# A change to a kernel

A Trainium2 kernel in Tile for eight cores. Each change is traced through the code before it is run; then its result is given, and at the end why.

## The inputs

From the reference program:

~~~python
kernel_name = 'mk_decoder_postln_d1_seqx_r4_9b294b'
~~~

The reference program's inputs, by name, type and shape, before any split over the cores:

~~~text
x: bfloat16 [4, 512, 256]
ctx_1024: bfloat16 [4, 512, 256]
mask_Bx1x1xS2_ff0: bfloat16 [4, 1, 1, 512]
L0_attn_Wq: bfloat16 [256, 256]
L0_attn_bq: bfloat16 [256]
L0_attn_Wk: bfloat16 [256, 256]
L0_attn_bk: bfloat16 [256]
L0_attn_Wv: bfloat16 [256, 256]
L0_attn_bv: bfloat16 [256]
L0_attn_Wg: bfloat16 [256, 1]
L0_attn_bg: bfloat16 [1]
L0_xattn_Wq: bfloat16 [256, 256]
L0_xattn_bq: bfloat16 [256]
L0_xattn_Wk: bfloat16 [256, 256]
L0_xattn_bk: bfloat16 [256]
L0_xattn_Wv: bfloat16 [256, 256]
L0_xattn_bv: bfloat16 [256]
L0_xattn_Wo: bfloat16 [256, 256]
L0_xattn_bo: bfloat16 [256]
L0_ffn_clip_x: bfloat16 [1]
L0_ffn_clip_down: bfloat16 [1]
L0_ffn_w_gate: bfloat16 [704, 256]
L0_ffn_w_up: bfloat16 [704, 256]
L0_ffn_w_down: bfloat16 [256, 704]
~~~

## The kernel

This version passes the check below. Lines that stand in the diff are not repeated here, as marked.

~~~python
import numpy as np
import ml_dtypes
import concourse.bass as bass
# ... lines 4 to 9 stand in the diff
OP = mybir.AluOpType
AX = mybir.AxisListType
# ... lines 12 to 22 stand in the diff
    return {
        "x": (("core_a", "core_b"), None, None),
        "ctx_1024": (("core_a", "core_b"), None, None),
        "mask_Bx1x1xS2_ff0": (("core_a", "core_b"), None, None, None),
        "L0_ffn_w_gate": (allax, None),
        "L0_ffn_w_up": (allax, None),
        "L0_ffn_w_down": (allax, None),
    }
def kernel(tc, ins, outs):
    nc = tc.nc
    out_flat = outs[0].flatten_outer_dims() if hasattr(outs[0], "flatten_outer_dims") else outs[0][:, :, :].flatten_outer_dims()
# ... lines 34 to 48 stand in the diff
        gath_d = ct([128, 8, 6, 32], BF, "gath_d")
# ... lines 50 to 92 stand in the diff
        nc.sync.dma_start(out=wu_g[:], in_=ins["L0_ffn_w_up"][:, :])
        wd_g = ct([32, FF], BF, "wdown_raw")
        nc.sync.dma_start(out=wd_g[:], in_=ins["L0_ffn_w_down"][:, :])
        nc.gpsimd.dma_start(out=bcol[:, 1:2], in_=ins["L0_ffn_clip_x"][:].unsqueeze(0).broadcast_to([128, 1]))
# ... lines 97 to 140 stand in the diff
            for t in range(4):
                p = ps.tile([128, 2, 128], BF, name=name + "_ps", tag="m")
                for k in range(2):
                    nc.tensor.transpose(p[:, k, :], src[:, t, k * 128 : (k + 1) * 128], identb[:])
                eng = engs[t % len(engs)]
                if eng is nc.scalar:
# ... lines 147 to 333 stand in the diff
            )
            p = ps.tile([128, 2, 128], BF, name="cT_ps", tag="m")
            for k in range(2):
                nc.tensor.transpose(p[:, k, :], cn[:, k * 128 : (k + 1) * 128], identb[:])
            cT = wp.tile([128, 2, 128], BF, name="cT")
            nc.vector.tensor_copy(out=cT[:], in_=p[:])
            p = psm("wo_ps")
            for k in range(2):
# ... lines 342 to 374 stand in the diff
            scl = wp.tile([npart, 1], F32, name=name + "_s")
            nc.vector.tensor_scalar(out=scl[:], in0=am[:], scalar1=1.0 / 127.0, scalar2=None, op0=OP.mult)
            inv = wp.tile([npart, 1], F32, name=name + "_i")
            nc.vector.reciprocal(inv[:], scl[:])
            t1 = wp.tile([npart, ncol], F32, name=name + "_t")
            nc.vector.tensor_scalar(out=t1[:], in0=raw[:], scalar1=inv[:], scalar2=127.0, op0=OP.mult, op1=OP.min)
            nc.vector.tensor_scalar(out=t1[:], in0=t1[:], scalar1=-128.0, scalar2=MAGIC, op0=OP.max, op1=OP.add)
            q = wp.tile([npart, ncol], BF, name=name + "_q")
            nc.vector.tensor_scalar(out=q[:], in0=t1[:], scalar1=MAGIC, scalar2=scl[:], op0=OP.subtract, op1=OP.mult)
            return q
        gsend = ct([128, 4, FR], BF, "gsend")
        dsend = ct([128, 6, 32], BF, "dsend")
        nc.gpsimd.memset(dsend[:], 0.0)
        gq = quant_w(wg_g, FR, D, "qg")
        uq = quant_w(wu_g, FR, D, "qu")
        dq = quant_w(wd_g, 32, FF, "qd")
        p = ps.tile([128, 4, FR], BF, name="wT_ps", tag="m")
        for n, q in enumerate((gq, uq)):
            for k in range(2):
                nc.tensor.transpose(p[:, 2 * n + k, :], q[:, k * 128 : (k + 1) * 128], identb[0:FR, 0:FR])
        nc.vector.tensor_copy(out=gsend[:], in_=p[:])
        p = ps.tile([128, 6, 32], BF, name="dT_ps", tag="m")
        for t in range(6):
            w = 128 if t < 5 else 64
            nc.tensor.transpose(p[0:w, t, :], dq[:, 128 * t : 128 * t + w], identb[0:32, 0:32])
        nc.vector.tensor_copy(out=dsend[:, 0:5, :], in_=p[:, 0:5, :])
        nc.vector.tensor_copy(out=dsend[0:64, 5, :], in_=p[0:64, 5, :])
        with tc.collective(replica_groups=GROUPS, shared_outs=[gath_gu[:], gath_d[:]], sems=2, stream="w") as cc:
            s0, s1 = cc.sems
            inc = cc.remote_dma_broadcast_einops(gath_gu[:], gsend[:], remote_sem=s0, repeat="R p a c -> S p a R c")
            inc1 = cc.remote_dma_broadcast_einops(gath_d[:], dsend[:], remote_sem=s1, repeat="R p a c -> S p R a c")
# ... lines 406 to 417 stand in the diff
            nc.vector.tensor_reduce(out=m[:], in_=mxcols, axis=AX.X, op=OP.max)
            p = ps.tile([1, 128], F32, name="gm_ps", tag="m")
            nc.tensor.transpose(p[:], m[:], identf[:])
            ms = ct([1, 1], F32, "gm_s" + str(which))
            nc.vector.tensor_reduce(out=ms[:], in_=p[:], axis=AX.X, op=OP.max)
            with tc.collective(replica_groups=GROUPS, shared_outs=[dst[:]], sems=1, stream=stream) as cc:
                (sem,) = cc.sems
                inc = cc.remote_dma_broadcast_einops(dst[:], ms[:], remote_sem=sem, repeat="R p f -> S p (R f)")
                cc.wait_inc(sem, inc, acquire=[dst[:]])
            p = ps.tile([128, 8], F32, name="gb_ps", tag="m")
            nc.tensor.matmul(p[:], lhsT=ones_row[:], rhs=dst[:], start=True, stop=True)
            gm = wp.tile([128, 1], F32, name="gm_g")
            nc.vector.tensor_reduce(out=gm[:], in_=p[:], axis=AX.X, op=OP.max)
            scl = ct([128, 1], F32, "gscl" + str(which))
            nc.vector.tensor_tensor(out=scl[:], in0=gm[:], in1=cl[:, which : which + 1], op=OP.mult)
            inv = ct([128, 1], F32, "ginv" + str(which))
            nc.vector.reciprocal(inv[:], scl[:])
            return scl, inv
        sx, ix = global_max(mx1[:], mx_all1, "m1", 0)
        nc.scalar.preload_act_table_set("silu_and_others")
        xt = ct([128, 2 * NQ], F32, "xq_t")
        xqT = ct([128, 2, NQ], BF, "xqT")
        nc.vector.tensor_scalar(out=xt[:], in0=x2T[:].rearrange("p k q -> p (k q)"), scalar1=ix[:], scalar2=127.0, op0=OP.mult, op1=OP.min)
        nc.vector.tensor_scalar(out=xt[:], in0=xt[:], scalar1=-128.0, scalar2=MAGIC, op0=OP.max, op1=OP.add)
        nc.vector.tensor_scalar(out=xqT[:].rearrange("p k q -> p (k q)"), in0=xt[:], scalar1=MAGIC, scalar2=None, op0=OP.subtract)
        hT = ct([128, 6, NQ], F32, "hT")
        mx2 = ct([128, 4], F32, "mx2")
        nc.vector.memset(mx2[:], 0.0)
        for uu in range(3):
            pg = ps.tile([128, 2, 2, NQ], F32, name="ffn_ps", tag="s")
            for n in range(2):
                for tt in range(2):
                    t = 2 * uu + tt
                    w = 128 if t < 5 else 64
                    for k in range(2):
                        nc.tensor.matmul(
                            pg[0:w, n, tt, :], lhsT=gath_gu[:, 2 * n + k, :, :].rearrange("p r c -> p (r c)")[:, 128 * t : 128 * t + w], rhs=xqT[:, k, :], start=(k == 0), stop=(k == 1)
                        )
            sil = wp.tile([128, 2, NQ], F32, name="sil")
            parts = [(128, slice(0, 2))] if uu < 2 else [(128, slice(0, 1)), (64, slice(1, 2))]
            for i, (np_, sl) in enumerate(parts):
                nc.scalar.activation(out=sil[0:np_, sl, :], in_=pg[0:np_, 0, sl, :], func=ACT.Silu, scale=sx[0:np_, :])
                hs = hT[0:np_, 2 * uu + sl.start : 2 * uu + sl.stop, :]
                nc.vector.scalar_tensor_tensor(
                    out=hs.rearrange("p a q -> p (a q)"), in0=pg[0:np_, 1, sl, :].rearrange("p a q -> p (a q)"), scalar=sx[0:np_, :],
                    in1=sil[0:np_, sl, :].rearrange("p a q -> p (a q)"), op0=OP.mult, op1=OP.mult,
                )
                nc.vector.tensor_reduce(out=mx2[0:np_, uu + i : uu + i + 1], in_=hs, axis=AX.XY, op=OP.max, apply_absolute_value=True)
        sh, ihv = global_max(mx2[:], mx_all2, "m2", 1)
        hq = ct([128, 6, NQ], BF, "hq")
        for uu in range(3):
            parts = [(128, 2 * uu, 2 * uu + 2)] if uu < 2 else [(128, 4, 5), (64, 5, 6)]
            for np_, lo, hi in parts:
                hv = hT[0:np_, lo:hi, :].rearrange("p a q -> p (a q)")
                nc.vector.tensor_scalar(out=hv, in0=hv, scalar1=ihv[0:np_, :], scalar2=127.0, op0=OP.mult, op1=OP.min)
                nc.vector.tensor_scalar(out=hv, in0=hv, scalar1=-128.0, scalar2=MAGIC, op0=OP.max, op1=OP.add)
                nc.vector.tensor_scalar(out=hq[0:np_, lo:hi, :].rearrange("p a q -> p (a q)"), in0=hv, scalar1=MAGIC, scalar2=None, op0=OP.subtract)
        yb = ct([128, 2, D], BF, "yb")
        for t in range(2):
            p = psm("dn_ps")
            for it in range(6):
                np_ = 128 if it < 5 else 64
                nc.tensor.matmul(
                    p[:, 0:D], lhsT=hq[0:np_, it, t * 128 : (t + 1) * 128], rhs=gath_d[0:np_, :, it, :],
                    start=(it == 0), stop=(it == 5),
# ... lines 483 to 489 stand in the diff
                cc.wait_inc(sem, inc, acquire=[fin[:, t, :, :]])
            eng = nc.sync if t == 0 else nc.scalar
            eng.dma_start(out=out_flat.rearrange("(r t p) d -> t p r d", t=2, p=128)[t], in_=fin[:, t, :, :])
~~~

## The check

Each version is built for the chip and then run in the instruction-level simulator with its race detector on. The run must end, and the outputs must be finite and agree with the reference within bounds. A version can fail by a data race, a semaphore race, a deadlock, NaN or inf, wrong values, a read of memory that it has not written, or a refusal by the build. The simulator fills memory that was never written with NaN and refuses most reads of bytes that still belong to an earlier tile. Tile gives a tile its slot at its first write; tiles of one tag take their slots in the order in which the code first writes them, while other ready work may be reordered; a deadlock over slots is found when the kernel is built.

## Change 1, to the kernel above

~~~diff
--- before.py
+++ after.py
@@ -4,6 +4,7 @@
 import concourse.tile as tile
 from concourse import mybir
 F32 = mybir.dt.float32
+F16 = mybir.dt.float16
 BF = mybir.dt.bfloat16
 I32 = mybir.dt.int32
 ACT = mybir.ActivationFunctionType
@@ -12,11 +13,11 @@
 S = 512
 D = 256
 H = 16
-DH = 16
 NQ = 256
 FF = 704
 FR = 88
 MAGIC = 12582912.0
+LN510 = float(np.log(510.0))
 GROUPS = [list(range(8))]
 def input_shard_spec():
     allax = ("core_a", "core_b", "hbm")
@@ -34,15 +35,21 @@
     ident_np = np.eye(128, dtype=np.float32)
     identb_d = nc.inline_tensor(ident_np.astype(ml_dtypes.bfloat16), name="ident_bf")
     identf_d = nc.inline_tensor(ident_np, name="ident_f32")
-    sgn_np = np.stack([np.full((128, 1), -256.0, np.float32), np.full((128, 1), 256.0, np.float32)])
-    sgn_d = nc.inline_tensor(sgn_np, name="half_shift")
+    par = (np.arange(128) // 16) % 2
+    cst_d = nc.inline_tensor(np.stack([1.0 - par, par, np.full(128, 1e-5), np.zeros(128)], 1).astype(np.float32), name="cst")
+    dist = np.zeros((2, 128, 4, NQ), np.float32)
+    for hf in range(2):
+        j = np.arange(128)[:, None, None] + 128 * np.arange(4)[None, :, None]
+        i = np.arange(NQ)[None, None, :] + hf * NQ
+        dist[hf] = 2.0 - np.abs(i - j)
+    dist_d = nc.inline_tensor(dist.reshape(2, 128, 4 * NQ).astype(np.float16), name="dist")
     with (
         tc.sbuf_pool(name="const", bufs=1) as cp,
         tc.sbuf_pool(name="work", bufs=2) as wp,
-        tc.sbuf_pool(name="probs", bufs=4) as pp,
+        tc.sbuf_pool(name="probs", bufs=8) as pp,
         tc.psum_pool(name="ps", bufs=2) as ps,
     ):
-        nc.scalar.preload_act_table_set("exp_and_others")
+        nc.scalar.preload_act_table_set("natural_log_exp_and_others")
         def ct(shape, dt, name):
             return cp.tile(shape, dt, name=name)
         gath_gu = ct([128, 4, 8, FR], BF, "gath_gu")
@@ -50,43 +57,46 @@
         mx_all1 = ct([1, 8], F32, "mx_all1")
         mx_all2 = ct([1, 8], F32, "mx_all2")
         fin = ct([128, 2, 8, 256], BF, "fin")
-        half = nc.sync.partition_id() % 2
-        own_off = half * 256
-        oth_off = (1 - half) * 256
-        x_d = ins["x"]
         xa = ct([128, 4, D], BF, "xa")
-        nc.sync.dma_start(out=xa[:, 0:2, :], in_=x_d[0, bass.ds(own_off, 256), :].rearrange("(t p) d -> p t d", p=128))
-        nc.sync.dma_start(out=xa[:, 2:4, :], in_=x_d[0, bass.ds(oth_off, 256), :].rearrange("(t p) d -> p t d", p=128))
+        nc.sync.dma_start(out=xa[:], in_=ins["x"][0].rearrange("(t p) d -> p t d", p=128))
         identb = ct([128, 128], BF, "identb")
         nc.scalar.dma_start(out=identb[:], in_=identb_d[:, :])
         def load_w(name, eng):
             t = ct([128, 2, D], BF, name + "_raw")
             eng.dma_start(out=t[:], in_=ins[name][:, :].rearrange("(k p) n -> p k n", p=128))
             return t
-        wk1 = load_w("L0_attn_Wk", nc.scalar)
+        wk1 = load_w("L0_attn_Wk", nc.sync)
         wq1 = load_w("L0_attn_Wq", nc.scalar)
-        wg = ct([128, 2, 1], BF, "wg")
-        nc.gpsimd.dma_start(out=wg[:], in_=ins["L0_attn_Wg"][:, :].rearrange("(k p) n -> p k n", p=128))
-        brow = ct([1, 4, D], BF, "brow")
-        for n, nm in enumerate(["L0_attn_bq", "L0_attn_bk", "L0_xattn_bq", "L0_xattn_bk"]):
-            nc.gpsimd.dma_start(out=brow[:, n, :], in_=ins[nm][:].unsqueeze(0))
-        wv1 = load_w("L0_attn_Wv", nc.sync)
+        rows1 = ct([3, D], BF, "rows1")
+        nc.gpsimd.dma_start(out=rows1[0:1, :], in_=ins["L0_attn_bk"][:].unsqueeze(0))
+        nc.gpsimd.dma_start(out=rows1[1:2, :], in_=ins["L0_attn_bq"][:].unsqueeze(0))
+        nc.gpsimd.dma_start(out=rows1[2:3, :], in_=ins["L0_attn_Wg"][:, :].rearrange("p n -> n p"))
         bcol = ct([128, 4], BF, "bcol")
         nc.gpsimd.dma_start(out=bcol[:, 0:1], in_=ins["L0_attn_bg"][:].unsqueeze(0).broadcast_to([128, 1]))
-        sgn = ct([128, 1], F32, "sgn")
-        nc.sync.dma_start(out=sgn[:], in_=sgn_d[bass.ds(half, 1), :, :].rearrange("a p n -> (a p) n"))
+        cst = ct([128, 4], F32, "cst")
+        nc.sync.dma_start(out=cst[:], in_=cst_d[:, :])
+        wv1 = load_w("L0_attn_Wv", nc.scalar)
+        dsti = ct([128, 4, NQ], F16, "dsti")
+        half = nc.sync.partition_id() % 2
+        nc.sync.dma_start(out=dsti[:].rearrange("p k q -> p (k q)"), in_=dist_d[bass.ds(half, 1), :, :].rearrange("a p n -> (a p) n"))
         ca = ct([128, 4, D], BF, "ca")
         nc.sync.dma_start(out=ca[:], in_=ins["ctx_1024"][0].rearrange("(t p) d -> p t d", p=128))
-        wk2 = load_w("L0_xattn_Wk", nc.scalar)
+        wk2 = load_w("L0_xattn_Wk", nc.sync)
         wv2 = load_w("L0_xattn_Wv", nc.sync)
-        wq2 = load_w("L0_xattn_Wq", nc.scalar)
+        wq2 = load_w("L0_xattn_Wq", nc.sync)
         wo2 = load_w("L0_xattn_Wo", nc.sync)
         bv1b = ct([128, D], BF, "bv1b")
         nc.gpsimd.dma_start(out=bv1b[:], in_=ins["L0_attn_bv"][:].unsqueeze(0).broadcast_to([128, D]))
+        rows2 = ct([3, D], BF, "rows2")
+        nc.gpsimd.dma_start(out=rows2[0:1, :], in_=ins["L0_xattn_bk"][:].unsqueeze(0))
+        nc.gpsimd.dma_start(out=rows2[1:2, :], in_=ins["L0_xattn_bq"][:].unsqueeze(0))
+        nc.gpsimd.dma_start(out=rows2[2:3, :], in_=ins["L0_xattn_bv"][:].unsqueeze(0))
+        mrow = ct([128, 4], BF, "mrow")
+        nc.gpsimd.dma_start(
+            out=mrow[:], in_=ins["mask_Bx1x1xS2_ff0"][0, 0, 0, :].rearrange("(k p) -> p k", p=128), allow_slow_non_contiguous=True
+        )
         bob = ct([128, D], BF, "bob")
         nc.gpsimd.dma_start(out=bob[:], in_=ins["L0_xattn_bo"][:].unsqueeze(0).broadcast_to([128, D]))
-        bv2c = ct([128, 2], BF, "bv2c")
-        nc.gpsimd.dma_start(out=bv2c[:], in_=ins["L0_xattn_bv"][:].rearrange("(k p) -> p k", p=128), allow_slow_non_contiguous=True)
         wg_g = ct([FR, D], BF, "wgate_raw")
         nc.sync.dma_start(out=wg_g[:], in_=ins["L0_ffn_w_gate"][:, :])
         wu_g = ct([FR, D], BF, "wup_raw")
@@ -97,44 +107,14 @@
         nc.gpsimd.dma_start(out=bcol[:, 2:3], in_=ins["L0_ffn_clip_down"][:].unsqueeze(0).broadcast_to([128, 1]))
         identf = ct([128, 128], F32, "identf")
         nc.sync.dma_start(out=identf[:], in_=identf_d[:, :])
-        mrow = ct([128, 4], BF, "mrow")
-        nc.gpsimd.dma_start(
-            out=mrow[:], in_=ins["mask_Bx1x1xS2_ff0"][0, 0, 0, :].rearrange("(k p) -> p k", p=128), allow_slow_non_contiguous=True
-        )
-        wpad = {}
-        for nm in ("wk1", "wq1", "wk2", "wq2"):
-            wpad[nm] = ct([128, 2, H, 32], BF, nm + "_pad")
-            nc.gpsimd.memset(wpad[nm][:], 0.0)
-        bpad = ct([1, 4, H, 32], BF, "bpad")
-        nc.gpsimd.memset(bpad[:], 0.0)
-        one1 = ct([1, 1], BF, "one1")
-        nc.vector.memset(one1[:], 1.0)
+        even, odd, eps = cst[:, 0:1], cst[:, 1:2], cst[:, 2:3]
+        pe_off = (nc.tensor.partition_id() % 2) * NQ
+        pool_off = (nc.gpsimd.partition_id() % 2) * 2
         ones_row = ct([1, 128], F32, "ones_row")
         nc.vector.memset(ones_row[:], 1.0)
         v1 = ct([128, 4, H, 17], BF, "v1")
-        nc.gpsimd.memset(v1[:], 1.0)
+        nc.vector.memset(v1[:, :, :, 16], 1.0)
         v2 = ct([128, 4, H, 17], BF, "v2")
-        def pad_copy(eng, nm, raw):
-            eng.tensor_copy(
-                out=wpad[nm][:, :, :, 0:16].rearrange("p k h d -> p (k h) d"),
-                in_=raw[:].rearrange("p k (h d) -> p (k h) d", d=16),
-            )
-        pad_copy(nc.vector, "wk1", wk1)
-        pad_copy(nc.vector, "wq1", wq1)
-        nc.vector.tensor_copy(
-            out=bpad[:, :, :, 0:16].rearrange("p k h d -> p (k h) d"),
-            in_=brow[:].rearrange("p k (h d) -> p (k h) d", d=16),
-        )
-        wgb = ct([128, 2, 128], BF, "wgb")
-        nc.vector.tensor_copy(out=wgb[:], in_=wg[:].broadcast_to([128, 2, 128]))
-        b_half = ct([128, 1], F32, "b_half")
-        nc.vector.tensor_scalar(out=b_half[:], in0=bcol[:, 0:1], scalar1=0.5, scalar2=None, op0=OP.mult)
-        nij = ct([128, 4, NQ], F32, "nij")
-        for hf in range(2):
-            nc.gpsimd.iota(
-                nij[:, 2 * hf : 2 * hf + 2, :], pattern=[[-128, 2], [1, NQ]], base=0, channel_multiplier=-1,
-                allow_small_or_imprecise_dtypes=True,
-            )
         def psm(name):
             return ps.tile([128, 512], F32, name=name, tag="m")
         def transpose_tokens(src, dstT, name, engs):
@@ -147,187 +127,196 @@
                     nc.scalar.copy(out=dstT[:, :, t * 128 : (t + 1) * 128], in_=p[:])
                 else:
                     eng.tensor_copy(out=dstT[:, :, t * 128 : (t + 1) * 128], in_=p[:])
+        def bias_cols(rows, name):
+            p = ps.tile([128, 2, 3], F32, name=name + "_ps", tag="o")
+            for k in range(2):
+                nc.tensor.matmul(p[:, k, :], lhsT=rows[:, k * 128 : (k + 1) * 128], rhs=identb[0:3, 0:3], start=True, stop=True)
+            return p
+        def q_bias(bcols, col, name):
+            t = ct([128, 2, 2], F32, name)
+            nc.vector.tensor_scalar(out=t[:, 0, :], in0=bcols[:, :, col], scalar1=even, scalar2=None, op0=OP.mult)
+            nc.vector.tensor_scalar(out=t[:, 1, :], in0=bcols[:, :, col], scalar1=odd, scalar2=None, op0=OP.mult)
+            return t
+        def proj_K(dst, w, srcT, bcols, name, engs):
+            for g in range(2):
+                p = psm(name + "_ps")
+                for k in range(2):
+                    nc.tensor.matmul(p[:], lhsT=w[:, k, g * 128 : (g + 1) * 128], rhs=srcT[:, k, :], start=(k == 0), stop=(k == 1))
+                if engs[g] is nc.scalar:
+                    nc.scalar.activation(out=dst[:, g, :], in_=p[:], func=ACT.Identity, bias=bcols[:, g, 0:1], scale=1.0)
+                else:
+                    nc.vector.tensor_scalar(out=dst[:, g, :], in0=p[:], scalar1=bcols[:, g, 0:1], scalar2=None, op0=OP.add)
+        def proj_V(dst, w, srcT, name, engs, kscale=None):
+            for tp in range(2):
+                p = psm(name + "_ps")
+                for t in range(2):
+                    for k in range(2):
+                        nc.tensor.matmul(
+                            p[:, t * D : (t + 1) * D], lhsT=srcT[:, k, (2 * tp + t) * 128 : (2 * tp + t + 1) * 128], rhs=w[:, k, :], start=(k == 0), stop=(k == 1)
+                        )
+                if kscale is None:
+                    src = p[:].rearrange("p (a d) -> p a d", d=16)
+                    dd = dst[:, 2 * tp : 2 * tp + 2, :, 0:16].rearrange("p t h d -> p (t h) d")
+                    if engs[tp] is nc.scalar:
+                        nc.scalar.copy(out=dd, in_=src)
+                    else:
+                        nc.vector.tensor_copy(out=dd, in_=src)
+                else:
+                    for t in range(2):
+                        nc.vector.tensor_scalar(
+                            out=dst[:, 2 * tp + t, :, 0:16], in0=p[:, t * D : (t + 1) * D].rearrange("p (h d) -> p h d", d=16),
+                            scalar1=kscale[:, 2 * tp + t : 2 * tp + t + 1], scalar2=None, op0=OP.mult,
+                        )
         xT = ct([128, 2, S], BF, "xT")
         transpose_tokens(xa, xT, "xT", [nc.vector, nc.scalar])
-        bias_c = ct([128, 4, 4], F32, "bias_c")
-        pb = ps.tile([128, 4, 4], F32, name="pb", tag="m")
-        for n in range(4):
-            for g in range(4):
-                nc.tensor.matmul(
-                    pb[:, n, g : g + 1], lhsT=bpad[:, n, 4 * g : 4 * g + 4, :].rearrange("p a b -> p (a b)"), rhs=one1[:], start=True, stop=True
-                )
-        nc.vector.tensor_copy(out=bias_c[:], in_=pb[:])
+        pb1 = bias_cols(rows1, "b1")
+        bc1 = ct([128, 2, 3], F32, "bc1")
+        nc.vector.tensor_copy(out=bc1[:], in_=pb1[:])
+        wgb = ct([128, 2, 128], BF, "wgb")
+        nc.vector.tensor_copy(out=wgb[:], in_=pb1[:, :, 2:3].broadcast_to([128, 2, 128]))
+        qb1 = q_bias(bc1, 1, "qb1")
+        k1T = ct([128, 2, S], BF, "k1T")
+        q1x = ct([128, 2, 2, NQ], BF, "q1x")
+        proj_K(k1T, wk1, xT, bc1, "k1", [nc.scalar, nc.vector])
+        for g in range(2):
+            p = psm("q1_ps")
+            for k in range(2):
+                nc.tensor.matmul(p[:, 0:NQ], lhsT=wq1[:, k, g * 128 : (g + 1) * 128], rhs=xT[:, k, bass.ds(pe_off, NQ)], start=(k == 0), stop=(k == 1))
+            nc.scalar.activation(out=q1x[:, g, 0, :], in_=p[:, 0:NQ], func=ACT.Identity, bias=qb1[:, 0, g : g + 1], scale=even)
+            nc.vector.tensor_scalar(out=q1x[:, g, 1, :], in0=p[:, 0:NQ], scalar1=odd, scalar2=qb1[:, 1, g : g + 1], op0=OP.mult, op1=OP.add)
         pz = psm("pz")
         for k in range(2):
-            nc.tensor.matmul(pz[:, 0:NQ], lhsT=wgb[:, k, :], rhs=xT[:, k, 0:NQ], start=(k == 0), stop=(k == 1))
+            nc.tensor.matmul(pz[:, 0:NQ], lhsT=wgb[:, k, :], rhs=xT[:, k, bass.ds(pe_off, NQ)], start=(k == 0), stop=(k == 1))
         for t in range(4):
             for k in range(2):
                 nc.tensor.matmul(
-                    pz[:, NQ + t : NQ + t + 1], lhsT=xT[:, k, t * 128 : (t + 1) * 128], rhs=wg[:, k, :], start=(k == 0), stop=(k == 1)
+                    pz[:, NQ + t : NQ + t + 1], lhsT=xT[:, k, t * 128 : (t + 1) * 128], rhs=wgb[:, k, 0:1], start=(k == 0), stop=(k == 1)
                 )
-        th = ct([128, NQ + 4], F32, "th")
-        nc.scalar.activation(out=th[:], in_=pz[:, 0 : NQ + 4], func=ACT.Tanh, bias=b_half[:], scale=0.5)
-        LN510 = float(np.log(510.0))
+        bgf = ct([128, 1], F32, "bgf")
+        nc.vector.tensor_copy(out=bgf[:], in_=bcol[:, 0:1])
+        ea = ct([128, NQ + 4], F32, "ea")
+        u = ct([128, NQ + 4], F32, "u")
+        z = ct([128, NQ + 4], F32, "z")
+        nc.vector.tensor_scalar(out=ea[:], in0=pz[:, 0 : NQ + 4], scalar1=bgf[:], scalar2=60.0, op0=OP.add, op1=OP.min)
+        nc.scalar.activation(out=ea[:], in_=ea[:], func=ACT.Exp)
+        nc.vector.tensor_scalar(out=ea[:], in0=ea[:], scalar1=1.0, scalar2=None, op0=OP.add)
+        nc.vector.reciprocal(u[:], ea[:])
         wrow = ct([128, NQ], F32, "wrow")
-        lnb = ct([128, 1], F32, "lnb")
-        nc.vector.memset(lnb[:], 0.5 * LN510)
-        nc.scalar.activation(out=wrow[:], in_=th[:, 0:NQ], func=ACT.Exp, bias=lnb[:], scale=-0.5 * LN510)
-        emask = ct([128, 4], F32, "emask")
-        nc.scalar.activation(out=emask[:], in_=mrow[:], func=ACT.Exp, scale=-1e9)
-        def proj_T(dst, wp_t, srcT, ncols, bias_idx, name, engs):
-            for g in range(4):
-                p = psm(name + "_ps")
-                for k in range(2):
-                    nc.tensor.matmul(
-                        p[:, 0:ncols],
-                        lhsT=wp_t[:, k, 4 * g : 4 * g + 4, :].rearrange("p a b -> p (a b)"),
-                        rhs=srcT[:, k, 0:ncols],
-                        start=(k == 0),
-                        stop=(k == 1),
-                    )
-                eng = engs[g % len(engs)]
-                if eng is nc.scalar:
-                    nc.scalar.activation(out=dst[:, g, 0:ncols], in_=p[:, 0:ncols], func=ACT.Identity, bias=bias_c[:, bias_idx, g : g + 1], scale=1.0)
-                else:
-                    eng.tensor_scalar(out=dst[:, g, 0:ncols], in0=p[:, 0:ncols], scalar1=bias_c[:, bias_idx, g : g + 1], scalar2=None, op0=OP.add)
-        def proj_V(dst, w, srcT, name, engs, kscale=None):
-            for t in range(4):
-                p = psm(name + "_ps")
-                for k in range(2):
-                    nc.tensor.matmul(p[:, 0:D], lhsT=srcT[:, k, t * 128 : (t + 1) * 128], rhs=w[:, k, :], start=(k == 0), stop=(k == 1))
-                eng = engs[t % len(engs)]
-                src = p[:, 0:D].rearrange("p (h d) -> p h d", d=16)
-                if kscale is not None:
-                    eng.tensor_scalar(out=dst[:, t, :, 0:16], in0=src, scalar1=kscale[:, t : t + 1], scalar2=None, op0=OP.mult)
-                elif eng is nc.scalar:
-                    nc.scalar.copy(out=dst[:, t, :, 0:16], in_=src)
-                else:
-                    eng.tensor_copy(out=dst[:, t, :, 0:16], in_=src)
-        k1T = ct([128, 4, S], BF, "k1T")
-        q1T = ct([128, 4, NQ], BF, "q1T")
-        proj_T(k1T, wpad["wk1"], xT, S, 1, "k1", [nc.scalar, nc.vector])
-        proj_T(q1T, wpad["wq1"], xT, NQ, 0, "q1", [nc.vector, nc.scalar])
+        nc.scalar.activation(out=wrow[:], in_=u[:, 0:NQ], func=ACT.Exp, scale=LN510)
+        nc.vector.tensor_scalar(out=z[:], in0=u[:], scalar1=-1.0, scalar2=1.0, op0=OP.mult, op1=OP.add)
+        zj1 = ct([128, 4], F32, "zj1")
+        nc.vector.tensor_scalar(out=zj1[:], in0=z[:, NQ : NQ + 4], scalar1=1.0, scalar2=None, op0=OP.add)
+        ub = ct([128, NQ], BF, "ub")
+        zb = ct([128, NQ], BF, "zb")
+        nc.gpsimd.tensor_copy(out=ub[:], in_=u[:, 0:NQ])
+        nc.gpsimd.tensor_copy(out=zb[:], in_=z[:, 0:NQ])
         pen = ct([128, 2, 4, 128], BF, "pen")
-        u = ct([128, NQ], F32, "u")
-        z = ct([128, NQ], F32, "z")
-        w2 = ct([128, NQ], F32, "w2")
-        zj = ct([128, 4], F32, "zj")
-        nc.vector.tensor_scalar(out=zj[:], in0=th[:, NQ : NQ + 4], scalar1=0.5, scalar2=0.5, op0=OP.mult, op1=OP.add)
-        nc.vector.tensor_scalar(out=u[:], in0=th[:, 0:NQ], scalar1=-0.5, scalar2=0.5, op0=OP.mult, op1=OP.add)
-        nc.vector.tensor_scalar(out=z[:], in0=th[:, 0:NQ], scalar1=0.5, scalar2=0.5, op0=OP.mult, op1=OP.add)
-        nc.vector.tensor_scalar(out=w2[:], in0=wrow[:], scalar1=2.0, scalar2=None, op0=OP.add)
-        nabs = ct([128, 4, NQ], F32, "nabs")
-        nc.scalar.activation(out=nabs[:, 0:2, :], in_=nij[:, 0:2, :], func=ACT.Abs)
-        nc.scalar.activation(out=nabs[:, 2:4, :], in_=nij[:, 2:4, :], func=ACT.Abs, bias=sgn[:], scale=1.0)
-        def penalty(t):
+        pA = ct([128, 4, NQ], BF, "pA")
+        pB = ct([128, 4, NQ], BF, "pB")
+        def pen_relu():
+            for kt in range(4):
+                nc.vector.tensor_scalar(out=pA[:, kt, :], in0=u[:, 0:NQ], scalar1=z[:, NQ + kt : NQ + kt + 1], scalar2=0.0, op0=OP.subtract, op1=OP.max)
+                nc.vector.tensor_scalar(out=pB[:, kt, :], in0=z[:, 0:NQ], scalar1=zj1[:, kt : kt + 1], scalar2=-1.0, op0=OP.subtract, op1=OP.max)
+        def penalty(t, eng):
             q = slice(t * 128, (t + 1) * 128)
-            ub = u[:, q].unsqueeze(1).broadcast_to([128, 4, 128])
-            zb = z[:, q].unsqueeze(1).broadcast_to([128, 4, 128])
-            wb = w2[:, q].unsqueeze(1).broadcast_to([128, 4, 128])
-            zjb = zj[:].unsqueeze(2).broadcast_to([128, 4, 128])
-            a1 = wp.tile([128, 4, 128], F32, name="a1")
-            a2 = wp.tile([128, 4, 128], F32, name="a2")
-            sc = wp.tile([128, 4, 128], F32, name="sc")
-            nc.gpsimd.tensor_tensor(out=a1[:], in0=ub, in1=zjb, op=OP.subtract)
-            nc.gpsimd.tensor_tensor(out=a2[:], in0=ub, in1=zjb, op=OP.add)
-            nc.vector.tensor_tensor(out=sc[:], in0=wb, in1=nabs[:, :, q], op=OP.subtract)
-            nc.vector.scalar_tensor_tensor(out=a1[:], in0=a1[:], scalar=0.0, in1=ub, op0=OP.max, op1=OP.mult)
-            nc.vector.scalar_tensor_tensor(out=a2[:], in0=a2[:], scalar=1.0, in1=zb, op0=OP.min, op1=OP.mult)
-            nc.vector.tensor_tensor(out=a1[:], in0=a1[:], in1=a2[:], op=OP.add)
-            nc.vector.scalar_tensor_tensor(out=a1[:], in0=sc[:], scalar=1.0, in1=a1[:], op0=OP.min, op1=OP.mult)
-            nc.vector.tensor_scalar(out=pen[:, t, :, :], in0=a1[:], scalar1=1e-32, scalar2=None, op0=OP.max)
-        def attn_tile(kT, qT, v, t, name, with_pen, mcol=None):
+            sc = wp.tile([128, 4, 128], F32, name="pen_sc")
+            scb = wp.tile([128, 4, 128], BF, name="pen_scb")
+            nc.gpsimd.tensor_tensor(out=sc[:], in0=dsti[:, :, q], in1=wrow[:, q].unsqueeze(1).broadcast_to([128, 4, 128]), op=OP.add)
+            nc.gpsimd.tensor_scalar(out=scb[:], in0=sc[:], scalar1=1.0, scalar2=1e-32, op0=OP.min, op1=OP.max)
+            eng.tensor_tensor(out=pA[:, :, q], in0=pA[:, :, q], in1=ub[:, q].unsqueeze(1).broadcast_to([128, 4, 128]), op=OP.mult)
+            eng.tensor_tensor(out=pB[:, :, q], in0=pB[:, :, q], in1=zb[:, q].unsqueeze(1).broadcast_to([128, 4, 128]), op=OP.mult)
+            eng.tensor_tensor(out=pA[:, :, q], in0=pA[:, :, q], in1=pB[:, :, q], op=OP.subtract)
+            eng.tensor_tensor(out=pA[:, :, q], in0=pA[:, :, q], in1=scb[:], op=OP.mult)
+            nc.vector.tensor_scalar(out=pen[:, t, :, :], in0=pA[:, :, q], scalar1=1e-32, scalar2=None, op0=OP.max)
+        def attn_tile(kT, qx, v, t, name, with_pen):
             O = ps.tile([128, H, 17], F32, name=name + "_O", tag="o")
-            for unit in range(8):
-                g, jj = unit // 2, 2 * (unit % 2)
-                sc = ps.tile([128, 2, 4, 128], F32, name=name + "_S", tag="s")
-                for a in range(2):
-                    r = slice(32 * (jj + a), 32 * (jj + a) + 16)
-                    for kt in range(4):
-                        nc.tensor.matmul(
-                            sc[:, a, kt, :],
-                            lhsT=kT[r, g, kt * 128 : (kt + 1) * 128],
-                            rhs=qT[r, g, t * 128 : (t + 1) * 128],
-                            start=True,
-                            stop=True,
+            for g in range(2):
+                for pp2 in range(2):
+                    Ps = []
+                    for kh in range(2):
+                        sc = ps.tile([128, 2, 2, 2, 128], F32, name=name + "_S", tag="s")
+                        for kt in range(2):
+                            for a in range(2):
+                                r = slice(32 * (2 * pp2 + a), 32 * (2 * pp2 + a) + 32)
+                                nc.tensor.matmul(
+                                    sc[:, a, :, kt, :],
+                                    lhsT=kT[r, g, (2 * kh + kt) * 128 : (2 * kh + kt + 1) * 128],
+                                    rhs=qx[r, g, :, t * 128 : (t + 1) * 128],
+                                    start=True,
+                                    stop=True,
+                                )
+                        P = pp.tile([128, 4, 2, 128], BF, name=name + "_P", tag="P")
+                        nc.scalar.activation(
+                            out=P[:].rearrange("p h k q -> p (h k q)"), in_=sc[:].rearrange("p a b k q -> p (a b k q)"), func=ACT.Exp, scale=0.25
                         )
-                P = pp.tile([128, 2, 4, 128], BF, name=name + "_P", tag="P")
-                nc.scalar.activation(out=P[:], in_=sc[:], func=ACT.Exp, scale=0.25)
-                if with_pen:
-                    P2 = pp.tile([128, 2, 4, 128], BF, name=name + "_P2", tag="P2")
-                    nc.vector.tensor_tensor(
-                        out=P2[:].rearrange("p a k q -> p a (k q)"),
-                        in0=P[:].rearrange("p a k q -> p a (k q)"),
-                        in1=pen[:, t, :, :].rearrange("p k q -> p (k q)").unsqueeze(1).broadcast_to([128, 2, 512]),
-                        op=OP.mult,
-                    )
-                    P = P2
-                for a in range(2):
-                    h = g * 4 + jj + a
-                    for kt in range(4):
-                        nc.tensor.matmul(O[:, h, :], lhsT=P[:, a, kt, :], rhs=v[:, kt, h, :], start=(kt == 0), stop=(kt == 3))
+                        if with_pen:
+                            nc.vector.tensor_tensor(
+                                out=P[:].rearrange("p h k q -> p h (k q)"),
+                                in0=P[:].rearrange("p h k q -> p h (k q)"),
+                                in1=pen[:, t, 2 * kh : 2 * kh + 2, :].rearrange("p k q -> p (k q)").unsqueeze(1).broadcast_to([128, 4, 256]),
+                                op=OP.mult,
+                            )
+                        Ps.append(P)
+                    for hh in range(4):
+                        h = 8 * g + 4 * pp2 + hh
+                        for kt in range(4):
+                            nc.tensor.matmul(O[:, h, :], lhsT=Ps[kt // 2][:, hh, kt % 2, :], rhs=v[:, kt, h, :], start=(kt == 0), stop=(kt == 3))
             return O
-        def normalize(O, name):
+        def normalize(O):
             rc = wp.tile([128, H], F32, name="rc")
             nc.vector.reciprocal(rc[:], O[:, :, 16])
             return rc
-        def layernorm(r, outs_, name):
+        def ln_stats(r):
             st = wp.tile([128, 6], F32, name="st")
             nc.vector.bn_stats(out=st[:], in_=r)
             mv = wp.tile([128, 2], F32, name="mv")
             nc.vector.bn_aggr(out=mv[:], in_=st[:])
-            ve = wp.tile([128, 1], F32, name="ve")
-            nc.vector.tensor_scalar(out=ve[:], in0=mv[:, 1:2], scalar1=1e-5, scalar2=None, op0=OP.add)
-            y = wp.tile([128, 1], F32, name="y")
-            ih = wp.tile([128, 1], I32, name="ih")
-            nc.vector.tensor_scalar(out=ih[:], in0=ve[:].bitcast(I32), scalar1=1, scalar2=None, op0=OP.logical_shift_right)
-            nc.vector.tensor_scalar(out=y[:].bitcast(I32), in0=ih[:], scalar1=-1.0, scalar2=1597463007.0, op0=OP.mult, op1=OP.add)
-            b = wp.tile([128, 1], F32, name="b")
-            for _ in range(3):
-                nc.vector.scalar_tensor_tensor(out=b[:], in0=y[:], scalar=ve[:], in1=y[:], op0=OP.mult, op1=OP.mult)
-                nc.vector.tensor_scalar(out=b[:], in0=b[:], scalar1=-0.5, scalar2=1.5, op0=OP.mult, op1=OP.add)
-                nc.vector.tensor_tensor(out=y[:], in0=y[:], in1=b[:], op=OP.mult)
-            for o in outs_:
-                nc.vector.tensor_scalar(out=o, in0=r, scalar1=mv[:, 0:1], scalar2=y[:], op0=OP.subtract, op1=OP.mult)
+            y = wp.tile([128, 2], F32, name="y")
+            nc.scalar.activation(out=y[:, 0:1], in_=mv[:, 1:2], func=ACT.Ln, bias=eps, scale=1.0)
+            nc.scalar.activation(out=y[:, 1:2], in_=y[:, 0:1], func=ACT.Exp, scale=-0.5)
+            return mv[:, 0:1], y[:, 1:2]
+        def ln_apply(eng, o, r, mean, rstd):
+            eng.tensor_scalar(out=o, in0=r, scalar1=mean, scalar2=rstd, op0=OP.subtract, op1=OP.mult)
         xb = ct([128, 2, D], F32, "xb")
         x1 = ct([128, 2, D], F32, "x1")
         x1b = ct([128, 2, D], BF, "x1b")
         x1r = ct([128, 2, D], F32, "x1r")
         x1T = ct([128, 2, NQ], BF, "x1T")
-        q2T = ct([128, 4, NQ], BF, "q2T")
+        q2x = ct([128, 2, 2, NQ], BF, "q2x")
         cbias = ct([128, D], F32, "cbias")
         def post_self(O, t):
-            rc = normalize(O, "s")
+            rc = normalize(O)
             r = wp.tile([128, D], F32, name="r1")
             nc.vector.tensor_tensor(
                 out=r[:].rearrange("p (h d) -> p h d", d=16), in0=O[:, :, 0:16], in1=rc[:].unsqueeze(2).broadcast_to([128, H, 16]), op=OP.mult
             )
             nc.vector.tensor_tensor(out=r[:], in0=r[:], in1=xb[:, t, :], op=OP.add)
-            layernorm(r[:], [x1b[:, t, :], x1[:, t, :]], "ln1")
+            mean, rstd = ln_stats(r[:])
+            ln_apply(nc.vector, x1b[:, t, :], r[:], mean, rstd)
+            ln_apply(nc.gpsimd, x1[:, t, :], r[:], mean, rstd)
             p = ps.tile([128, 2, 128], BF, name="x1T_ps", tag="m")
             for k in range(2):
                 nc.tensor.transpose(p[:, k, :], x1b[:, t, k * 128 : (k + 1) * 128], identb[:])
             nc.vector.tensor_copy(out=x1T[:, :, t * 128 : (t + 1) * 128], in_=p[:])
-            p = ps.tile([128, 4, 128], F32, name="q2_ps", tag="m")
-            for g in range(4):
+            p = ps.tile([128, 2, 128], F32, name="q2_ps", tag="m")
+            for g in range(2):
                 for k in range(2):
                     nc.tensor.matmul(
-                        p[:, g, :],
-                        lhsT=wpad["wq2"][:, k, 4 * g : 4 * g + 4, :].rearrange("p a b -> p (a b)"),
-                        rhs=x1T[:, k, t * 128 : (t + 1) * 128],
-                        start=(k == 0),
-                        stop=(k == 1),
+                        p[:, g, :], lhsT=wq2[:, k, g * 128 : (g + 1) * 128], rhs=x1T[:, k, t * 128 : (t + 1) * 128], start=(k == 0), stop=(k == 1)
                     )
-            nc.vector.tensor_tensor(
-                out=q2T[:, :, t * 128 : (t + 1) * 128], in0=p[:], in1=bias_c[:, 2, :].unsqueeze(2).broadcast_to([128, 4, 128]), op=OP.add
-            )
+            for b, m in enumerate((even, odd)):
+                nc.vector.scalar_tensor_tensor(
+                    out=q2x[:, :, b, t * 128 : (t + 1) * 128], in0=p[:], scalar=m, in1=qb2[:, b, :].unsqueeze(2).broadcast_to([128, 2, 128]),
+                    op0=OP.mult, op1=OP.add,
+                )
+        def resid(t):
             nc.gpsimd.tensor_tensor(out=x1r[:, t, :], in0=x1[:, t, :], in1=cbias[:], op=OP.add)
         x2 = ct([128, 2, D], F32, "x2")
         x2b = ct([128, 2, D], BF, "x2b")
         x2T = ct([128, 2, NQ], BF, "x2T")
         mx1 = ct([128, 2], F32, "mx1")
         def post_cross(O, t):
-            rc = normalize(O, "c")
+            rc = normalize(O)
             cn = wp.tile([128, D], BF, name="cn")
             nc.vector.tensor_tensor(
                 out=cn[:].rearrange("p (h d) -> p h d", d=16), in0=O[:, :, 0:16], in1=rc[:].unsqueeze(2).broadcast_to([128, H, 16]), op=OP.mult
@@ -342,33 +331,44 @@
                 nc.tensor.matmul(p[:, 0:D], lhsT=cT[:, k, :], rhs=wo2[:, k, :], start=(k == 0), stop=(k == 1))
             r = wp.tile([128, D], F32, name="r2")
             nc.vector.tensor_tensor(out=r[:], in0=p[:, 0:D], in1=x1r[:, t, :], op=OP.add)
-            layernorm(r[:], [x2b[:, t, :], x2[:, t, :]], "ln2")
+            mean, rstd = ln_stats(r[:])
+            ln_apply(nc.vector, x2b[:, t, :], r[:], mean, rstd)
+            ln_apply(nc.vector, x2[:, t, :], r[:], mean, rstd)
             nc.vector.tensor_reduce(out=mx1[:, t : t + 1], in_=x2[:, t, :], axis=AX.X, op=OP.max, apply_absolute_value=True)
             p = ps.tile([128, 2, 128], BF, name="x2T_ps", tag="m")
             for k in range(2):
                 nc.tensor.transpose(p[:, k, :], x2b[:, t, k * 128 : (k + 1) * 128], identb[:])
             nc.scalar.copy(out=x2T[:, :, t * 128 : (t + 1) * 128], in_=p[:])
-        penalty(0)
-        proj_V(v1, wv1, xT, "v1", [nc.vector])
-        nc.gpsimd.tensor_tensor(out=xb[:], in0=xa[:, 0:2, :], in1=bv1b[:].unsqueeze(1).broadcast_to([128, 2, D]), op=OP.add)
-        O10 = attn_tile(k1T, q1T, v1, 0, "a1", True)
-        penalty(1)
-        pad_copy(nc.vector, "wk2", wk2)
-        pad_copy(nc.vector, "wq2", wq2)
+        pen_relu()
+        penalty(0, nc.vector)
+        proj_V(v1, wv1, xT, "v1", [nc.vector, nc.vector])
+        O10 = attn_tile(k1T, q1x, v1, 0, "a1", True)
+        nc.gpsimd.tensor_tensor(out=xb[:], in0=xa[:, bass.ds(pool_off, 2), :], in1=bv1b[:].unsqueeze(1).broadcast_to([128, 2, D]), op=OP.add)
+        penalty(1, nc.gpsimd)
         cT_all = ct([128, 2, S], BF, "cT_all")
         transpose_tokens(ca, cT_all, "ctxT", [nc.vector])
-        k2T = ct([128, 4, S], BF, "k2T")
-        proj_T(k2T, wpad["wk2"], cT_all, S, 3, "k2", [nc.vector])
-        proj_V(v2, wv2, cT_all, "v2", [nc.vector], kscale=emask)
-        nc.vector.tensor_copy(out=v2[:, :, :, 16], in_=emask[:].unsqueeze(2).broadcast_to([128, 4, H]))
+        pb2 = bias_cols(rows2, "b2")
+        bc2 = ct([128, 2, 3], F32, "bc2")
+        nc.vector.tensor_copy(out=bc2[:], in_=pb2[:])
+        qb2 = q_bias(bc2, 1, "qb2")
         bv2b = ct([128, 2, 128], BF, "bv2b")
-        nc.vector.tensor_copy(out=bv2b[:], in_=bv2c[:].unsqueeze(2).broadcast_to([128, 2, 128]))
+        nc.gpsimd.tensor_copy(out=bv2b[:], in_=bc2[:, :, 2:3].broadcast_to([128, 2, 128]))
+        post_self(O10, 0)
+        k2T = ct([128, 2, S], BF, "k2T")
+        proj_K(k2T, wk2, cT_all, bc2, "k2", [nc.vector, nc.vector])
         p = psm("cb_ps")
         for k in range(2):
             nc.tensor.matmul(p[:, 0:D], lhsT=bv2b[:, k, :], rhs=wo2[:, k, :], start=(k == 0), stop=(k == 1))
         nc.vector.tensor_tensor(out=cbias[:], in0=p[:, 0:D], in1=bob[:], op=OP.add)
-        post_self(O10, 0)
-        O11 = attn_tile(k1T, q1T, v1, 1, "a1", True)
+        resid(0)
+        O11 = attn_tile(k1T, q1x, v1, 1, "a1", True)
+        emask = ct([128, 4], F32, "emask")
+        nc.scalar.activation(out=emask[:], in_=mrow[:], func=ACT.Exp, scale=-1e9)
+        proj_V(v2, wv2, cT_all, "v2", [nc.vector, nc.vector], kscale=emask)
+        nc.gpsimd.tensor_copy(out=v2[:, :, :, 16], in_=emask[:].unsqueeze(2).broadcast_to([128, 4, H]))
+        O20 = attn_tile(k2T, q2x, v2, 0, "a2", False)
+        post_self(O11, 1)
+        resid(1)
         def quant_w(raw, npart, ncol, name):
             am = wp.tile([npart, 1], F32, name=name + "_am")
             nc.vector.tensor_reduce(out=am[:], in_=raw[:], axis=AX.X, op=OP.max, apply_absolute_value=True)
@@ -406,12 +406,12 @@
             cc.wait_inc(s0, inc, acquire=[gath_gu[:]])
             cc.wait_inc(s1, inc1, acquire=[gath_d[:]])
         cl = ct([128, 2], F32, "cl")
-        nc.scalar.activation(out=cl[:], in_=bcol[:, 1:3], func=ACT.Tanh, scale=0.5)
-        nc.vector.tensor_scalar(out=cl[:], in0=cl[:], scalar1=0.5 / 127.0, scalar2=0.5 / 127.0, op0=OP.mult, op1=OP.add)
-        post_self(O11, 1)
-        O20 = attn_tile(k2T, q2T, v2, 0, "a2", False)
+        nc.vector.tensor_scalar(out=cl[:], in0=bcol[:, 1:3], scalar1=-1.0, scalar2=60.0, op0=OP.mult, op1=OP.min)
+        nc.scalar.activation(out=cl[:], in_=cl[:], func=ACT.Exp)
+        nc.vector.tensor_scalar(out=cl[:], in0=cl[:], scalar1=127.0, scalar2=127.0, op0=OP.mult, op1=OP.add)
+        nc.vector.reciprocal(cl[:], cl[:])
+        O21 = attn_tile(k2T, q2x, v2, 1, "a2", False)
         post_cross(O20, 0)
-        O21 = attn_tile(k2T, q2T, v2, 1, "a2", False)
         post_cross(O21, 1)
         def global_max(mxcols, dst, stream, which):
             m = wp.tile([128, 1], F32, name="gm_l")
@@ -483,7 +483,8 @@
                 )
             r = wp.tile([128, D], F32, name="r3")
             nc.vector.scalar_tensor_tensor(out=r[:], in0=p[:, 0:D], scalar=sh[:], in1=x2[:, t, :], op0=OP.mult, op1=OP.add)
-            layernorm(r[:], [yb[:, t, :]], "ln3")
+            mean, rstd = ln_stats(r[:])
+            ln_apply(nc.vector, yb[:, t, :], r[:], mean, rstd)
             with tc.collective(replica_groups=GROUPS, shared_outs=[fin[:, t, :, :]], sems=1, stream="f%d" % t) as cc:
                 (sem,) = cc.sems
                 inc = cc.remote_dma_broadcast_einops(fin[:, t, :, :], yb[:, t, :], remote_sem=sem, repeat="R p f -> S p R f")
~~~

### Trace

1. Hunks in order.
- Header: adds F16 and LN510, drops DH.
- Constants: `cst_d` [128,4] and `dist_d` [2,128,1024] fp16 replace the shift table. Pool `probs` goes from 4 to 8 buffers, and the preload names the log-and-exp set.
- Loads: `xa` arrives in natural token order. `rows1`/`rows2` [3,256], `cst` and `dsti` are new.
- Setup: padded weights, iota and `b_half` go. Register offsets `pe_off` and `pool_off` are added.
- Projections: `bias_cols` (tag "o"), `q_bias`, `proj_K`, paired `proj_V`, `q1x`, and a gate by Exp.
- Attention: penalty in bf16, score tile [128,2,2,2,128] (tag "s"), `P` in tag "P".
- Layernorm uses Ln and Exp on ScalarE. `post_self`, `resid` and `post_cross` are reordered.
- `cl` is computed by Exp and reciprocal, and ln3 uses the new helpers.

2. Names. Do leftovers read removed names (`bias_c`, `wpad`, `brow`, `wg`, `sgn`, `th`, `DH`)? The kept lines use `identb`, `cl`, `bcol`, `mx1`, `x2T`, `x2`, all still made. `post_self` reads `qb2` through its closure, and `qb2 = q_bias(bc2, 1, "qb2")` runs before `post_self(O10, 0)`. `cbias` is written before `resid(0)`. No name is missing.

3. PSUM room. Tag "m" is at most 2 KiB, one bank. Tag "s" is 2·2·2·128·4 = 4096 B, two banks, equal to `ffn_ps`. Tag "o" is 16·17·4 = 1088 B, one bank; the bias tile is 24 B. With 2 buffers that is 2·(1+2+1) = 8 banks, exactly full, so it fits.

4. Slots of tag "o". First writes run pb1, O10, pb2, O11, O20, O21. pb1 is last read by the `wgb` copy, so pb2 can follow it. O11 needs pb2 or O10 freed, and the `bc2` copy and `post_self(O10, 0)` both stand earlier. O20 can take the other of these two slots. O21 needs O11 freed, and `post_self(O11, 1)` precedes it. No wait points forward. In tag "m", each tile is evacuated right after its matmuls; `pz` is read once by the `ea` line. Tag "P" has 8 slots and each head group holds two tiles. No slot cycle appears.

5. Score matmuls. First trip g=0, pp2=0, kh=0, kt=0, a=0: rows 0:32, output `sc[:, 0, :, 0, :]`, shape [128,2,128], against `qx[0:32, 0, :, 0:128]`, shape [32,2,128]. For a=1 the rows are 32:64. Do two row tiles meet in one bank, which the Trainium skill's PSUM page says raises a collision? One `a` block is 2·2·128·4 = 2048 B, so a=0 lies in the first bank and a=1 in the second. kt=0 and kt=1 of one `a` share both bank and row tile. Last trip pp2=1: rows 64:96 and 96:128, in slots reused only after the Exp that reads them. Each output is one `start=True, stop=True` matmul, so clearing the bits of the bank loses no sum. This closes.

6. Head mapping. Rows 32·(2·pp2+a) hold heads 4·pp2+2a and the next one. `par = (np.arange(128) // 16) % 2` zeroes the other head's query rows, including the bias, since `qb1` is masked too. The 32-row contraction then gives head 4·pp2+2a+b. `sc` flattens as (a b k q) into `P` as (h k q), so hh = 2a+b. The V matmul uses `h = 8 * g + 4 * pp2 + hh`; the last is 8+4+3 = 15. Keys: kt=3 reads `Ps[1][:, hh, 1, :]`, block 2·1+1 = 3. The mapping agrees.

7. Bias columns. rows [3,128] transposed times a 3×3 identity gives column c = row c. bk is 0, bq 1, Wg or bv 2. `proj_K` uses column 0 and `q_bias` column 1; `wgb` and `bv2b` use column 2. `bv2b` is copied on GpSimd from `bc2`, which is SBUF, not from PSUM. All three rows are loaded before the read, so no NaN enters.

8. Token order. `xa` tiles now hold keys 0..511 in order. The old code put own rows first, so does each consumer of own rows follow? Q and the gate read `xT[:, k, bass.ds(pe_off, NQ)]`: offset 0 or 256, end at most 512. The residual reads `xa[:, bass.ds(pool_off, 2), :]`, offset 0 or 2 of 4. `dist[hf]` uses i = q + 256·hf and j = p + 128·k, selected by the same parity. Every own-row reader follows. Each register comes from the engine using it. The pages do not describe a register offset on a matmul operand in detail; the range is legal and the element alignment holds.

9. Gate algebra. u = 1/(1+e^x), equal to the old 0.5−0.5·tanh(x/2). `wrow` = exp(LN510·u), as before. z = 1−u. The clamp at 60 keeps Exp finite, and a very negative x gives u = 1. `ea` reads 260 columns of `pz`: 256 from the first group and four from the token loop, all written.

10. Penalty. `pA` = max(u−zj, 0). `pB` = max(z−zj−1, −1) = −min(u+zj, 1). `pA*ub − pB*zb` is the old sum of two non-negative terms, so bf16 rounding stays relative without cancellation. `scb` clamps below at 1e-32 before the product instead of after; with a non-negative factor and the final max the result matches. fp16 holds 2−|i−j|, an integer down to −509, exactly. Could bf16 exceed the bounds? The errors are a few parts per thousand on weights that numerator and denominator share; `P` was already bf16. This is a mild residual risk.

11. V tiles. `v1[:, :, :, 16]` is set to 1 and `proj_V` writes 0:16 for t = 0..3 (tp 0 and 1, two each). The merged view (t h) has a uniform step of 17 elements, since t steps 16·17. The two groups in one bank run one after the other, so the second `start` harms no open sum. `v2` column 16 comes from `emask` on GpSimd and the rest from the scaled copy. Everything read is written.

12. Operand legality. `scale=even` and `bias=eps` are [128,1] F32 pointers. `tensor_scalar` pairs `odd` with `qb1` and `mean` with `rstd`, all F32. In `q2x`, only `p` comes from PSUM. `penalty(1, nc.gpsimd)` touches only SBUF, as does the GpSimd `ln_apply`. The dsti DMA is fp16 to fp16, so no cast lands on the sync queue. Compute operands start at partition 0 except the legal 32-row slices.

13. Layernorm and tables. Ln(var + 1e-5), then Exp(−0.5·) gives the reciprocal root; both inputs are finite. The Trainium skill's ScalarE page lists natural_log_exp_and_others as holding both. ln3 runs after the silu preload and needs Ln and Exp again. The same page says a back-end pass puts a load before every activation that needs one, so this costs time rather than correctness.

14. `cl`: reciprocal(127·e^(−x)+127) = sigmoid(x)/127, the old value. Collectives, their semaphores and acquires are unaltered. `yb`, `ms`, `gsend` and `dsend` are still written before their sends.

15. Weighing. No fault is certain on any schedule. The riskiest new access is the full-strip score matmul with row tiles sharing an "s" tile; `sc[:, a, :, kt, :]` closes it by giving each row tile its own bank. What remains is the register-offset reads on the tensor and GpSimd engines, and bf16 penalty accuracy. The forecast is a pass.

Verdict before the run: it passes the check (chance of passing: 83 in 100).

### Result

The version passed the check.

## Why change 1 passed

A near version read memory that it had not written, or went out of bounds:

~~~text
concourse.bass_interp.WorkerFailure: Worker process crashed during simulation: 1 (exit code 1), 2 (exit code 1), 3 (exit code 1), 4 (exit code 1), 5 (exit code 1), 6 (exit code 1), 7 (exit code 1), 8 (exit code 1)
Worker 1 raised RuntimeError: Attempt to read data for sbuf tensor cbias_258 (id: 59) accessed memory that's uninitialized
(The other workers' errors are in this exception's `raised`, and on stderr.)
~~~

From that version to this one:

~~~diff
--- before.py
+++ after.py
@@ -310,4 +310,5 @@
                     op0=OP.mult, op1=OP.add,
                 )
+        def resid(t):
             nc.gpsimd.tensor_tensor(out=x1r[:, t, :], in0=x1[:, t, :], in1=cbias[:], op=OP.add)
         x2 = ct([128, 2, D], F32, "x2")
@@ -360,4 +361,5 @@
             nc.tensor.matmul(p[:, 0:D], lhsT=bv2b[:, k, :], rhs=wo2[:, k, :], start=(k == 0), stop=(k == 1))
         nc.vector.tensor_tensor(out=cbias[:], in0=p[:, 0:D], in1=bob[:], op=OP.add)
+        resid(0)
         O11 = attn_tile(k1T, q1x, v1, 1, "a1", True)
         emask = ct([128, 4], F32, "emask")
@@ -367,4 +369,5 @@
         O20 = attn_tile(k2T, q2x, v2, 0, "a2", False)
         post_self(O11, 1)
+        resid(1)
         def quant_w(raw, npart, ncol, name):
             am = wp.tile([npart, 1], F32, name=name + "_am")
~~~

The place that could most easily have broken is `cbias`. In this version `post_self(O10, 0)` is called before the projection that makes `cbias`: only afterwards come the `cb_ps` matmuls and `nc.vector.tensor_tensor(out=cbias[:], in0=p[:, 0:D], in1=bob[:], op=OP.add)`.

In the near version the residual add, `nc.gpsimd.tensor_tensor(out=x1r[:, t, :], in0=x1[:, t, :], in1=cbias[:], op=OP.add)`, was still the tail of `post_self`. The call for t=0 therefore read `cbias` before any line had written it, and the message names that tensor: `cbias_258` "accessed memory that's uninitialized".

Tile orders conflicting accesses by the order in which the code traces them. A read traced before the write has no producer to wait for; the later write is merely ordered after the read. This rule follows from Tile's tracking of access history, and the message agrees with it.

`def resid(t):` takes the add out of `post_self`, and `resid(0)` stands after the write of `cbias`. `resid(1)` follows `post_self(O11, 1)`, which writes `x1[:, 1, :]`. Both halves of `x1r` are thus written before `post_cross` reads `x1r[:, t, :]`. A function definition traces no instruction, so only the place of the call counts.

The trace in hindsight. Step 2 decided it: "`cbias` is written before `resid(0)`" is the line that separates this version from the near one, though the last step ranks the score matmuls as the riskiest access instead. The recounts hold: tag "s" 4096 B, tag "o" 1088 B, eight banks in all, last head 15, key block 3.

Step 9 is right that "a very negative x gives u = 1", since u = 1/(1+e^x).

The result settles the open doubts on the register-offset reads by the tensor and GpSimd engines and on the bf16 penalty, for the check alone. Step 13 rested on the back end's table loads, which no simulator run shows for a chip.

To carry over. When a change moves a call to a helper earlier, list every buffer the helper reads, captured ones included, and check that each is written above the new call; a read traced before its write gets no wait.
